# A change to a kernel

A Trainium2 kernel in raw Bass. Each change is traced through the code before it is run; then its result is given, and at the end why.

## The inputs

From the reference program:

~~~python
kernel_name = 'mk_decoder_preln_d1_seqx_r4_966d47'
~~~

The reference program's inputs, by name, type and shape:

~~~text
x: float32 [16, 256, 256]
ctx_768: float32 [16, 77, 192]
L0_attn_w_qkv: float32 [256, 768]
L0_attn_b_qkv: float32 [768]
L0_attn_w_proj: float32 [256, 256]
L0_attn_b_proj: float32 [256]
L0_attn_bias_table: float32 [225, 16]
L0_xattn_Wq: float32 [256, 1024]
L0_xattn_Wk: float32 [192, 1024]
L0_xattn_Wv: float32 [192, 1024]
L0_xattn_Wo: float32 [1024, 256]
L0_xattn_bo: float32 [256]
L0_ffn_router_w: float32 [256, 8]
L0_ffn_router_b: float32 [8]
L0_ffn_w1: float32 [8, 256, 2048]
L0_ffn_b1: float32 [8, 2048]
L0_ffn_w2: float32 [8, 1024, 256]
L0_ffn_b2: float32 [8, 256]
~~~

## The kernel

This version passes the check below. Parts that the changes do not touch are left out, as marked.

~~~python
from contextlib import ExitStack
import concourse.bass as bass
from concourse import mybir
F32 = mybir.dt.float32
F32R = mybir.dt.float32r
BF16 = mybir.dt.bfloat16
I32 = mybir.dt.int32
U32 = mybir.dt.uint32
ALU = mybir.AluOpType
ACT = mybir.ActivationFunctionType
X = mybir.AxisListType.X
P = 128
B, N, C = 16, 256, 256
KC = C // P
WS, SHIFT = 8, 4
# ... lines 16 to 19 left out
CTX, CTXD = 77, 192
GB = 4
NG = B // GB
BLK = N // WS
E, HID = 8, 1024
HC = HID // P
ET = 256
NT = B * N // ET + E - 1
TT = B * N // P
SCATTERED = 2 * 16
REGION = B * N + ET
EPS = 1e-5
A_ORDER = (["NM", "S0", "S1", "S2", "S3", "S4", "S5", "O0", "S6", "S7", "O1", "O2", "O3"]
           + ["XN2'", "Q0'", "Q1'", "XN3", "Q2'", "Q3'"])
D_ORDER = ([f"PV{v}" for v in range(8)] + ["PROJ'", "X2", "MAX0'", "MAX1'", "MAX2'", "MAX3'", "LOG"]
           + ["MAX4'", "MAX5'", "RANK", "MAX6'", "MAX7'"])
PAIRS = B // 2
A_FIRST = (["CTX.0"] + [f"{name}.{i + (name == 'CTX')}" for i in range(PAIRS)
                        for name in ("CTX", "K0", "K1", "K2", "V0", "V1", "V2", "V3") if name != "CTX" or i + 1 < PAIRS]
           + ["XN2'", "Q0'", "Q1'", "Q2'", "Q3'"])
D_FIRST = ["PROJ'"] + [f"MAX{m}'" for m in range(8)]
A_BANKS, D_BANKS = 4, 2
# ... lines 42 to 48 stand in the diff
def at(order, first, banks, name, j, b, last=False):
    if isinstance(j, int) and j < 0:
        return first.index(name), first.index(name) % banks
# ... lines 52 to 55 left out
        self.eng, self.sem, self.before, self.per_turn, self.turn, self.n = eng, sem, 0, 0, 0, 0
    def loop(self, turn, per_turn):
        self.before, self.n, self.turn, self.per_turn = self.before + self.n, 0, turn, per_turn
    def after_loop(self, turns):
        self.before, self.turn, self.per_turn = self.before + turns * self.per_turn, 0, 0
# ... lines 61 to 63 left out
    def done(self, ins):
        ins.then_inc(self.sem, 1)
        self.n += 1
        self.eng.wait_ge(self.sem, self.turn * self.per_turn + (self.before + self.n))
def then(eng, ins, sem, value):
    ins.then_inc(sem, 1)
    eng.wait_ge(sem, value)
def decoder_layer(nc, x, ctx_768, w_qkv, b_qkv, w_proj, b_proj, bias_table, Wq, Wk, Wv, Wo, bo,
                  router_w, router_b, w1, b1, w2, b2, out):
    tokens = nc.dram_tensor("tokens", (B * N, 2 * C), F32, kind="Internal").ap()
    ids = nc.dram_tensor("ids", (E * REGION, 1), I32, kind="Internal").ap()
    k_cols = nc.dram_tensor("k_cols", (B, P, CH * CTX), F32, kind="Internal").ap()
    v_rows = nc.dram_tensor("v_rows", (B, CTX, INNER), F32, kind="Internal").ap()
    b1_cols = nc.dram_tensor("b1_cols", (E, P, 2 * HC), F32, kind="Internal").ap()
    def half_of(ap, j, half):
        rows = ap[bass.ds(j, 1)].rearrange("a (k r) c -> r (a k) c", r=WS)
        return rows[SHIFT:WS] if half == 0 else rows[0:SHIFT]
    with ExitStack() as whole:
        def keep(name, shape, dt=F32):
            return whole.enter_context(nc.sbuf_tensor(name, shape, dt))
        ident = keep("ident", [P, P])
        identb = keep("identb", [P, P], BF16)
        staged = keep("staged", [P, 3, HC * C])
        counts = keep("counts", [P, E])
        e_less_8 = keep("e_less_8", [P, E])
        b1_stored = whole.enter_context(nc.semaphore("b1_stored"))
        tokens_stored = [whole.enter_context(nc.semaphore(f"tokens_stored{i}")) for i in range(2)]
        scattered = whole.enter_context(nc.semaphore("scattered"))
        w_in = [whole.enter_context(nc.semaphore(f"w_in{i}")) for i in range(3)]
        trunk(nc, x, ctx_768, w_qkv, b_qkv, w_proj, b_proj, bias_table, Wq, Wk, Wv, Wo, bo, router_w, router_b, b1,
              w1, w2, half_of, tokens, tokens_stored, ids, scattered, ident, identb, staged, w_in, counts, e_less_8,
              b1_cols, b1_stored, k_cols, v_rows)
        experts(nc, w1, w2, b2, out, tokens, tokens_stored, ids, scattered, ident, staged, w_in, counts, e_less_8,
                b1_cols, b1_stored)
def trunk(nc, x, ctx_768, w_qkv, b_qkv, w_proj, b_proj, bias_table, Wq, Wk, Wv, Wo, bo, router_w, router_b, b1,
          w1, w2, half_of, tokens, tokens_stored, ids, scattered, ident, identb, staged, w_in, counts, e_less_8,
          b1_cols, b1_stored, k_cols, v_rows):
    x_flat = x.rearrange("b n c -> b (n c)")
    tokens_of = tokens.rearrange("(b n) c -> b n c", b=B)
    with ExitStack() as st:
        def sb(name, shape, dt=F32):
            return st.enter_context(nc.sbuf_tensor(name, shape, dt))
        def sem(name):
            return st.enter_context(nc.semaphore(name))
        psA = st.enter_context(nc.psum_tensor("psA", [P, A_BANKS, 512], F32))
        psD = st.enter_context(nc.psum_tensor("psD", [P, D_BANKS, 512], F32))
        psW = st.enter_context(nc.psum_tensor("psW", [P, 2, 512], F32))
# ... lines 111 to 123 left out
        half_exp = sb("half_exp", [P, WS])
        eps = sb("eps", [P, WS])
# ... lines 126 to 129 left out
        idle2 = sb("idle2", [P, 1])
# ... lines 131 to 136 left out
        probs = sb("probs", [P, WS, WS * H])
        red = sb("red", [P, WS * H])
        oT = sb("oT", [P, KC, GB, WS, BLK])
        xb = sb("xb", [P, 2, 2, C])
        ctx = sb("ctx", [P, B, CTXD])
        x1 = sb("x1", [P, 2, 2, C])
        xn = sb("xn", [P, 2, C])
        st2 = sb("st2", [P, 2, 2, 6])
# ... lines 145 to 150 stand in the diff
        qT = sb("qT", [P, CH, 2 * P])
        qTb = sb("qTb", [P, CH, 2 * P], BF16)
# ... lines 153 to 160 left out
        out_rows = sb("out_rows", [P, 2, 2, 2 * C])
        id_all = sb("id_all", [P, B, 2], I32)
        id_now = sb("id_now", [P, GB, 2], I32)
        no_id = sb("no_id", [P, E * REGION // P // 4], I32)
        first = sb("first", [P, 2])
# ... lines 166 to 172 stand in the diff
        upper = sb("upper", [P, P], BF16)
        ones = sb("ones", [P, P], BF16)
        region_row = sb("region_row", [P, E])
        lg = sb("lg", [P, 2, E])
        best = sb("best", [P, 2])
        cand = sb("cand", [P, 2, E])
        onehot = sb("onehot", [P, 2, E])
# ... lines 180 to 186 stand in the diff
        constants = sem("constants")
        xw_in = sem("xw_in")
# ... lines 189 to 195 left out
        shifted, exped, probs_ready = sem("shifted"), sem("exped"), sem("probs_ready")
        xb_biased, x1_biased = sem("xb_biased"), sem("x1_biased")
        var2, rstd2, normed2 = sem("var2"), sem("rstd2"), sem("normed2")
        var3, rstd3, normed3 = sem("var3"), sem("rstd3"), sem("normed3")
# ... lines 200 to 204 left out
        ids_cleared, id_ready = sem("ids_cleared"), sem("id_ready")
        N_WEIGHTS = 7 + WS
        block = st.enter_context(nc.Block())
        def A(name, j, b, last=False):
            return at(A_ORDER, A_FIRST, A_BANKS, name, j, b, last)
        def Dd(name, j, b, last=False):
# ... lines 211 to 215 left out
        def make_product(eng, tensor_tensor, n, i, query, probabilities, done):
            item = n * TMP_ITEMS + i
            eng.wait_ge(consumed, item + 1)
            if probabilities:
                a = qkv[:, :, 2 * C:3 * C].rearrange("p k (h d) -> p k h d", h=H)
                w = probs[:, :, query * H:(query + 1) * H].unsqueeze(3).to_broadcast([P, WS, H, D1])
# ... lines 222 to 226 left out
            done(tensor_tensor(o, a, w, ALU.mult))
        @block.sync
        def _(sp):
            def load_windows(n):
                seqs = x_flat[bass.ds(n * GB, GB)]
                windows = seqs.rearrange("a (w f) -> (a w) f", f=WS * C)
                sp.dma_start(xw[:, 0:SHIFT, :], windows[:, SHIFT * C:WS * C]).then_inc(xw_in, 16)
                for i in range(GB):
# ... lines 235 to 241 left out
            def load_keys(j):
                sp.dma_start(kT[:], k_cols[bass.ds(j, 1)].rearrange("a p (u k) -> (a p) u k", u=CH)).then_inc(k_in, 16)
            def load_values(j):
                sp.dma_start(vo[0:CTX, :, 0:D2], v_rows[bass.ds(j, 1)].rearrange("a k (h d) -> (a k) h d", h=H))\
# ... lines 246 to 255 left out
            for key in range(WS):
                row = 7 * (2 * WS - 1) + (WS - 1) - key
                sp.dma_start(relbias[:, key, :], bias_table[row:row + WS, :].rearrange("a h -> (a h)")
# ... lines 259 to 265 left out
            sp.dma_start(bo_b[:], bo.partition_broadcast(P)).then_inc(weights, 16)
            sp.dma_start(rw[:], router_w.rearrange("(k p) n -> p k n", p=P)).then_inc(weights, 16)
            sp.dma_start(rb_b[:], router_b.partition_broadcast(P)).then_inc(weights, 16)
# ... lines 269 to 271 left out
            for rows in ids.rearrange("(i p k) a -> i p (k a)", i=4, p=P):
# ... lines 273 to 283 left out
            def turn(g, more):
                if more:
                    sp.wait_ge(consumed, 2 + TMP_ITEMS * (g + 1))
                    load_windows(g + 1)
                for b in range(GB):
                    j = g * GB + b
                    if more or b < GB - 2:
                        sp.wait_ge(a_full, A("NM", j, b)[0] + 1)
                        load_tiles(j + 2, b)
                    if more or b < GB - 1:
# ... lines 294 to 306 left out
        def _(pool):
            s = Steps(pool, pool_step)
            def rstd(variance, ve, rs, k, ready, signal, value):
                pool.wait_ge(ready, value)
                s.done(nc.gpsimd.tensor_tensor(ve, variance, eps[:, 0:k], ALU.add))
                then(pool, nc.gpsimd.tensor_tensor(rs, ve, half_exp[:, 0:k], ALU.pow), signal, value)
            def rstd1_of(n):
                rstd(mv1[:, :, 1], ve1[:], rs1[:], WS, var1, rstd1, n + 1)
            s.done(nc.gpsimd.memset(ident[:], 0.0))
            s.done(nc.gpsimd.memset(identb[:], 0.0))
            for m in (ident, identb):
                nc.gpsimd.affine_select(out=m[:], in_=m[:], compare_op=ALU.not_equal, fill=1.0, base=0,
# ... lines 319 to 324 stand in the diff
            s.done(nc.gpsimd.memset(ctxT[:], 0.0))
            s.done(nc.gpsimd.memset(wk[CTXD - P:P, 1, :], 0.0))
# ... lines 327 to 335 left out
            for dst, step, first_value in ((e_less_8, 1, -E), (region_row, REGION, 0)):
                s.done(nc.gpsimd.iota(dst[:], pattern=[[step, E]], base=first_value, channel_multiplier=0,
# ... lines 338 to 344 stand in the diff
                s.done(nc.gpsimd.iota(id_all[32 * q:32 * (q + 1), :, :], pattern=[[N, B], [-SHIFT, 2]], base=q + SHIFT,
                                      channel_multiplier=WS))
            s.done(nc.gpsimd.memset(no_id[:], B * N))
            nc.gpsimd.memset(vo[:], 1.0).then_inc(constants, 1)
            pool.wait_ge(constants, 3)
            def product_of(n, i, query, probabilities):
                make_product(pool, nc.gpsimd.tensor_tensor, n, i, query, probabilities,
                             lambda ins: then(pool, ins, product, product_count(n, i)))
            def add_projection_bias(j, b, loads):
                pool.wait_ge(tile_in[b % 2], loads)
# ... lines 355 to 364 stand in the diff
                                                   bo_b[:].unsqueeze(1).to_broadcast([P, 2, C]), ALU.add),
                     x1_biased, j + 1)
            pool.wait_ge(weights, 16 * N_WEIGHTS)
            pool.wait_ge(wd_done, 1 + WD_ITEMS)
            for i in POOL_FIRST:
                product_of(0, i, i, False)
            pool.wait_ge(probs_ready, 1)
            for i in POOL_FIRST:
                product_of(0, WS + i, i, True)
# ... lines 374 to 423 stand in the diff
                s.turned()
            s.after_loop(NG - 1)
            turn(NG - 1, False)
        @block.scalar
        def _(act):
# ... lines 429 to 433 left out
            def window_turned(n, k):
                item = n * WA_ITEMS + k
                act.wait_ge(wa_full, item + 1)
                src = psW[:, k % 2, :]
                then(act, nc.scalar.activation(
                    xnT[:, :, 2 * k:2 * k + 2, :].rearrange("p k i w -> p i k w"),
                    src.rearrange("p (i k w) -> p i k w", i=2, k=KC), copy), wa_done, item + 3)
            def output_turned(n, k):
# ... lines 442 to 444 left out
                for i in range(2):
                    dst = oT[:, :, :, 2 * k + i, :]
                    src = ps[:, i].rearrange("p k (b w) -> p k b w", b=GB)
                    if 2 * k < SHIFT:
                        last = nc.scalar.activation(dst, src, copy)
                    else:
                        nc.scalar.activation(dst[:, :, :, 1:BLK], src[:, :, :, 0:BLK - 1], copy)
                        last = nc.scalar.activation(dst[:, :, :, 0:1], src[:, :, :, BLK - 1:BLK], copy)
                then(act, last, wa_done, item + 3)
            def full(name, j, b, last=False):
# ... lines 455 to 460 stand in the diff
            def pair_turned(i):
                ps, value = full(f"CTX.{i}", -1, -1)
                nc.scalar.activation(ctxT[:, i % 2, 0, :], ps[:, 0:2 * CTX], copy)
                then(act, nc.scalar.activation(ctxT[0:CTXD - P, i % 2, 1, :], ps[0:CTXD - P, 2 * CTX:4 * CTX], copy),
                     a_done, value)
            def pair_kept(i):
                if i >= 2:
                    act.wait_ge(pair_stored[i % 2], 32 * (i // 2))
                for n in range(3):
                    ps, value = full(f"K{n}.{i}", -1, -1)
                    us = slice(3 * n, min(3 * n + 3, CH))
                    k = us.stop - us.start
                    then(act, nc.scalar.activation(
                        k_pair[i % 2][:, :, us, :].rearrange("p s u k -> p u s k"),
                        ps[:, 0:k * 2 * CTX].rearrange("p (u s k) -> p u s k", u=k, s=2), copy), a_done, value)
                for n in range(4):
                    ps, value = full(f"V{n}.{i}", -1, -1)
                    last = nc.scalar.activation(v_pair[i % 2][0:CTX, n // 2, n % 2 * 512:(n % 2 + 1) * 512],
                                                ps[0:CTX, :], copy)
                    then(act, last, a_done, value)
# ... lines 481 to 487 left out
            def queries_kept(q, j, b):
                ps, value = full(f"Q{q}'", j, b)
                nc.scalar.activation(qTb[:, 2 * q:2 * q + 2, :].rearrange("p u n -> p (u n)"), ps, copy)
                then(act, nc.scalar.activation(qT[:, 2 * q:2 * q + 2, :].rearrange("p u n -> p (u n)"), ps, copy),
                     a_done, value)
            def output2_turned(m, j, b):
                ps, value = full(f"O{m}", j, b)
                then(act, nc.scalar.activation(o2T[:, 2 * m:2 * m + 2, :].rearrange("p u n -> p (u n)"), ps, copy),
                     a_done, value)
# ... lines 497 to 502 left out
            for i in range(PAIRS):
# ... lines 504 to 506 left out
                if i == PAIRS // 2 - 1:
                    act.wait_ge(shifted, 1)
                    then(act, nc.scalar.activation(probs[:], probs[:], ACT.Exp), exped, 1)
# ... lines 510 to 515 stand in the diff
            def turn(g, more):
                n = g + 1
                for b in range(GB):
                    j = g * GB + b
                    ps, value = full("NM", j, b)
                    then(act, nc.scalar.activation(nmT[0:H, :], ps[0:H, 0:P].bitcast(BF16), copy), a_done, value)
                    for u in range(CH):
# ... lines 523 to 534 stand in the diff
                    for k in range(4):
                        if more and b == 3:
                            output_turned(n, k)
                        if k in (0, 2):
# ... lines 539 to 548 stand in the diff
                        queries_kept(3, j, b)
            with act.Fori(0, NG - 1) as g:
                turn(g, True)
            turn(NG - 1, False)
        @block.vector
        def _(dve):
# ... lines 555 to 561 left out
            def norm1_stats(n):
                dve.wait_ge(xw_in, (n + 1) * 16 * (2 * GB + 2))
# ... lines 564 to 570 left out
            def norm1(n):
                dve.wait_ge(rstd1, n + 1)
                for i in range(WS):
                    ins = nc.vector.tensor_scalar(xw[:, i, :], xw[:, i, :], mv1[:, i, 0:1], rs1[:, i:i + 1],
                                                  ALU.subtract, ALU.mult)
                    if i % 2:
                        then(dve, ins, normed1, n * 4 + i // 2 + 1)
            def window_qkv(n, pair, part):
# ... lines 579 to 581 left out
                if part < 2:
                    ins = nc.vector.tensor_tensor(qkv[:, 2 * pair + part, 0:2 * C], ps, bqkv_b[:, 0:2 * C], ALU.add)
                else:
                    ins = nc.vector.tensor_tensor(qkv[:, 2 * pair:2 * pair + 2, 2 * C:3 * C],
                                                  ps.rearrange("p (i c) -> p i c", i=2),
                                                  bqkv_b[:, 2 * C:3 * C].unsqueeze(1).to_broadcast([P, 2, C]), ALU.add)
                then(dve, ins, wd_done, item + 2)
            def sum_scores(n, i):
                item = n * TMP_ITEMS + i
                if not isinstance(n, int) or i in POOL_FIRST:
                    dve.wait_ge(product, product_count(n, i))
                then(dve, nc.vector.tensor_reduce(probs[:, :, i * H:(i + 1) * H],
                                                  products[i % 2][:].rearrange("p k (h d) -> p k h d", h=H),
                                                  axis=X, op=ALU.add), consumed, item + 3)
            by_key = probs[:].rearrange("p k m -> p m k")
            def window_shift(n):
                s.done(nc.vector.scalar_tensor_tensor(probs[:], probs[:], D1 ** -0.5, relbias[:], ALU.mult, ALU.add))
                s.done(nc.vector.tensor_reduce(red[:], by_key, axis=X, op=ALU.max))
                then(dve, nc.vector.tensor_tensor(probs[:], probs[:],
                                                  red[:].unsqueeze(1).to_broadcast([P, WS, WS * H]), ALU.subtract), shifted, n + 1)
            def window_divide(n):
                dve.wait_ge(exped, n + 1)
                s.done(nc.vector.tensor_reduce(red[:], by_key, axis=X, op=ALU.add))
                s.done(nc.vector.reciprocal(red[:], red[:]))
                then(dve, nc.vector.tensor_tensor(probs[:], probs[:], red[:].unsqueeze(1).to_broadcast([P, WS, WS * H]),
                                                  ALU.mult), probs_ready, n + 1)
            def sum_values(n, i):
                item = n * TMP_ITEMS + WS + i
                t = products[i % 2]
                if not isinstance(n, int) or i in POOL_FIRST:
                    dve.wait_ge(product, product_count(n, WS + i))
                then(dve, nc.vector.tensor_reduce(qkv[:, i, 0:C], t[:].rearrange("p k c -> p c k"), axis=X, op=ALU.add),
                     consumed, item + 3)
# ... lines 615 to 618 left out
            def start_sequence(j, b):
                ps, value = full("PROJ'", j, b)
                dve.wait_ge(xb_biased, j + 2)
                mine = x1[:, (b + 1) % 2]
                then(dve, nc.vector.tensor_tensor(mine.rearrange("p k c -> p (k c)"), ps,
                                                  xb[:, (b + 1) % 2].rearrange("p k c -> p (k c)"), ALU.add), d_done, value)
                for half in range(2):
                    ins = nc.vector.bn_stats(st2[:, 0, half, :], mine[:, half, :])
                s.done(ins)
                carry_waits()
                for half in range(2):
                    ins = nc.vector.bn_aggr(mv2[:, 0, half, :], st2[:, 0, half, :])
                then(dve, ins, var2, j + 2)
            def maxima(m, j, b):
                for t in range(2):
                    ps, value = full(f"MAX{2 * m + t}'", j, b)
# ... lines 635 to 646 stand in the diff
            for k in range(WD_ITEMS):
                window_qkv(0, k // 3, k % 3)
            dve.wait_ge(constants, 3)
            dve.wait_ge(weights, 16 * N_WEIGHTS)
            for i in range(WS):
                if i not in POOL_FIRST:
                    make_product(dve, nc.vector.tensor_tensor, 0, i, i, False, s.done)
                sum_scores(0, i)
            window_shift(0)
            window_divide(0)
            for i in range(WS):
                if i not in POOL_FIRST:
# ... lines 659 to 676 stand in the diff
                        sum_scores(n, 0)
# ... lines 678 to 688 stand in the diff
                        if u >= 4 and u % 2 == 0:
                            dve.wait_ge(a_full, A(f"O{u // 2 - 2}", j, b)[0] + 1)
                        s.done(nc.vector.reciprocal(rden[:], ps[:, :, D2]))
                        then(dve, nc.vector.tensor_tensor(
                            o2[:, u // 2 % 2, u % 2, :].rearrange("p (h d) -> p h d", h=4),
                            ps[:, :, 0:D2], rden[:].unsqueeze(2).to_broadcast([P, 4, D2]), ALU.mult), d_done, value)
                        if more and b == 0 and u == 0:
                            norm1(n)
# ... lines 697 to 717 stand in the diff
                    for half in range(2):
                        ins = nc.vector.bn_stats(st2[:, 1, half, :], mine[:, half, :])
                    s.done(ins)
                    carry_waits()
# ... lines 722 to 732 stand in the diff
                    dve.wait_ge(scattered, j * SCATTERED + SCATTERED)
                    item, bank = Dd("LOG", j, b, last)
                    dve.wait_ge(d_full, item + 1)
                    tt, reduce = nc.vector.tensor_tensor, nc.vector.tensor_reduce
                    then(dve, tt(lg[:], psD[:, bank, 0:2 * E].rearrange("p (k e) -> p k e", k=2),
                                 rb_b[:].unsqueeze(1).to_broadcast([P, 2, E]), ALU.add), d_done, item + D_BANKS + 1)
                    over_experts = [P, 2, E]
                    s.done(reduce(best[:], lg[:], axis=X, op=ALU.max))
                    s.done(tt(cand[:], lg[:], best[:].unsqueeze(2).to_broadcast(over_experts), ALU.is_equal))
                    s.done(tt(cand[:], cand[:], e_less_8[:].unsqueeze(1).to_broadcast(over_experts), ALU.mult))
                    s.done(reduce(first[:], cand[:], axis=X, op=ALU.min))
                    s.done(tt(onehot[:], e_less_8[:].unsqueeze(1).to_broadcast(over_experts),
                              first[:].unsqueeze(2).to_broadcast(over_experts), ALU.is_equal))
# ... lines 746 to 750 left out
                    s.done(tt(rank[:], psD[:, bank, 0:2 * E].rearrange("p (k e) -> p k e", k=2),
                              counts[:].unsqueeze(1).to_broadcast(over_experts), ALU.add))
                    then(dve, tt(counts[:], counts[:], psD[:, bank, 2 * E:3 * E], ALU.add), d_done, item + D_BANKS + 1)
                    if not last:
                        maxima(3, j, b)
# ... lines 756 to 762 stand in the diff
                s.turned()
            s.after_loop(NG - 1)
            turn(NG - 1, False)
        @block.tensor
        def _(pe):
# ... lines 768 to 787 left out
            def window_qkv(n, pair, part):
# ... lines 789 to 795 left out
                for i in ([2 * pair + part] if part < 2 else [2 * pair, 2 * pair + 1]):
                    cols = slice(0, 2 * C) if part < 2 else slice(2 * C, 3 * C)
                    dst = psW[:, k % 2, :] if part < 2 else psW[:, k % 2, (i % 2) * C:(i % 2 + 1) * C]
                    for c in range(KC):
                        ins = mm(dst, xnT[:, c, i, :], wqkv[:, c, cols], start=c == 0, stop=c == KC - 1)
                ins.then_inc(wd_full, 1)
            def output_turn(n, k):
                pe.wait_ge(consumed, 2 + n * TMP_ITEMS + WS + 2 * k + 2)
                if k < 2:
                    pe.wait_ge(wd_done, (n + 1) * WD_ITEMS + k)
                else:
                    pe.wait_ge(wa_done, n * WA_ITEMS + 4 + k + 1)
                for i in range(2):
                    for c in range(KC):
                        ins = nc.tensor.transpose(psW[:, k % 2, (i * KC + c) * P:(i * KC + c + 1) * P],
                                                  qkv[:, 2 * k + i, c * P:(c + 1) * P], ident[:])
                ins.then_inc(wa_full, 1)
            def project(j, b, group):
                q = (b + 1) % GB
# ... lines 815 to 867 left out
            def turn_normed(src, name, j, b, ready, value, last=False):
                pe.wait_ge(ready, value)
                ps = freeA(name, j, b, last)
                for c in range(KC):
                    for half in range(2):
                        ins = nc.tensor.transpose(ps[:, (c * 2 + half) * P:(c * 2 + half + 1) * P],
                                                  src[:, half, c * P:(c + 1) * P], ident[:])
                ins.then_inc(a_full, 1)
# ... lines 876 to 892 left out
            for k in range(4):
                output_turn(0, k)
            project(-1, -1, 0)
            turn_normed(xn, "XN2'", -1, -1, normed2, 1)
# ... lines 897 to 901 left out
            def turn(g, more):
                n = g + 1
                for b in range(GB):
                    j = g * GB + b
# ... lines 906 to 941 left out
                    last = not more and b == GB - 1
# ... lines 943 to 954 left out
                    for v in range(8):
                        values(v)
                        if more and b == 0 and v > 2:
                            window_qkv(n, *QKV_PARTS[v][0])
                        if more and b == 0 and v in (1, 2):
                            window_turn(n, 2 * v - 2)
# ... lines 961 to 973 stand in the diff
                    ps = freeD("X2", j, b, last)
                    for half in range(2):
                        for u in range(CH):
                            if half == 0 and u % 2 == 0:
# ... lines 978 to 986 stand in the diff
                    turn_normed(out_rows[:, b % 2, :, 0:C], "XN3", j, b, normed3, j + 1, last)
                    if not last:
# ... lines 989 to 1013 left out
def experts(nc, w1, w2, b2, out, tokens, tokens_stored, ids, scattered, ident, staged, w_in, counts, e_less_8,
# ... lines 1015 to 1019 left out
    with ExitStack() as st:
        def sb(name, shape, dt=F32):
            return st.enter_context(nc.sbuf_tensor(name, shape, dt))
        def sem(name):
            return st.enter_context(nc.semaphore(name))
        psH = st.enter_context(nc.psum_tensor("psH", [P, 2 * PAIR, 2, ET], F32))
        psY = st.enter_context(nc.psum_tensor("psY", [P, 2, 512], F32))
        psT = st.enter_context(nc.psum_tensor("psT", [P, KC, ET], F32))
        NX = NT - E
        NK = B * N // ET - 1
# ... lines 1030 to 1067 left out
        block = st.enter_context(nc.Block())
# ... lines 1069 to 1078 left out
        def _(sp):
            def expert(t):
                return sp.value_load(tile_ei[0:1, bass.ds(t, 1)], min_val=0, max_val=E - 1)
            def load_piece(t, e, i, wait=True):
                if wait:
                    sp.wait_ge(w_split[i], t)
                if i < KC:
                    src = w1[bass.ds(e, 1), i * P:(i + 1) * P, :].rearrange("a p n -> p (a n)")
                    sp.dma_start(staged[:, i, :], src).then_inc(w_in[i], 16)
                else:
                    src = w2[bass.ds(e, 1)].rearrange("a (k p) n -> p (a k) n", p=P)
                    sp.dma_start(staged[:, i, :].rearrange("p (k n) -> p k n", k=HC), src).then_inc(w_in[i], 16)
            def load_bias(e, par):
                sp.dma_start(b2s[:, par, :], b2[bass.ds(e, 1), :].rearrange("a c -> (a c)").partition_broadcast(P))\
                    .then_inc(bias_in[par], 16)
                sp.dma_start(b1s[:, par, :], b1_cols[bass.ds(e, 1)].rearrange("a p c -> (a p) c"))\
                    .then_inc(bias_in[par], 16)
# ... lines 1096 to 1102 stand in the diff
            load_bias(0, 0)
            load_bias(1, 1)
            for i in range(PIECES):
# ... lines 1106 to 1109 left out
            def tile(t, slot, turn):
# ... lines 1111 to 1120 left out
                if exists(t + 4):
                    sp.wait_ge(y_stored[par], (turn * 2 + slot // 2) * 32 + 64)
                    row = sp.value_load(tile_rowi[0:1, bass.ds(t + 4, 1)], min_val=0, max_val=E * REGION - ET)
                    load_ids(row, slot)
# ... lines 1125 to 1128 left out
        def _(pool):
            s = Steps(pool, pool_step)
            def carry_waits(i):
                nc.gpsimd.tensor_tensor(idle[:, i:i + 1], e_less_8[:, 0:1], e_less_8[:, 0:1], ALU.add)
            def gather(slot, turn, first=None):
# ... lines 1134 to 1136 left out
                for half in range(2):
                    nc.gpsimd.indirect_dma_start(
                        out=xs[:, slot, half, :], out_offset=None, in_=tokens[:, :],
                        in_offset=bass.IndirectOffsetOnAxis(ap=ids_now[:, slot, half:half + 1], axis=0),
                        bounds_check=B * N - 1, oob_is_err=False).then_inc(xs_in[slot], 16)
            def bias_x2(t, slot, turn):
                pool.wait_ge(xs_in[slot], turn * 32 + 32)
                pool.wait_ge(bias_in[slot % 2], (turn * 2 + slot // 2) * 32 + 32)
                nc.gpsimd.tensor_tensor(xs[:, slot, :, C:2 * C], xs[:, slot, :, C:2 * C],
                                        b2s[:, slot % 2:slot % 2 + 1, :].to_broadcast([P, 2, C]), ALU.add)\
                    .then_inc(x2_biased, 1)
            def scatter(t, slot):
                pool.wait_ge(y_done, t + 2)
                carry_waits(1)
                for half in range(2):
                    nc.gpsimd.indirect_dma_start(
                        out=out.rearrange("b n c -> (b n) c"),
                        out_offset=bass.IndirectOffsetOnAxis(ap=ids_now[:, slot, half:half + 1], axis=0),
                        in_=ys[:, slot % 2, half, :], in_offset=None,
                        bounds_check=B * N - 1, oob_is_err=False).then_inc(y_stored[slot % 2], 16)
            pool.wait_ge(tokens_stored[0], 32 * (B // 2 + 1))
            pool.wait_ge(tokens_stored[1], 32 * (B // 2 + 1))
# ... lines 1159 to 1165 left out
            for dst, step in ((k_tiles, ET), (extra_no, 1), (region_row, REGION)):
                s.done(nc.gpsimd.iota(dst[:], pattern=[[step, dst.shape[1]]], base=ET if dst is k_tiles else 0,
# ... lines 1168 to 1178 left out
        def _(dve):
            s = Steps(dve, vec_step)
            tt, reduce = nc.vector.tensor_tensor, nc.vector.tensor_reduce
            def over_experts(ap, n=NX):
                return ap.unsqueeze(2).to_broadcast([P, n, E])
            def over(ap, n=NX):
                return ap.unsqueeze(1).to_broadcast([P, n, E])
            def locate():
                dve.wait_ge(pool_step, 3)
                s.done(tt(cmp[:], counts[:].unsqueeze(2).to_broadcast([P, E, NK]),
# ... lines 1189 to 1218 left out
            def low_tokens(t, par):
                dve.wait_ge(x_high, t + 1)
                tt(xlow[:, par], psT[:], xhigh[:, par].bitcast(F32), ALU.subtract).then_inc(x_split, 1)
# ... lines 1222 to 1229 left out
            def gate_low(t, q):
                item = t * PAIRS_HID + q
                dve.wait_ge(g_high, item + 1)
                tt(glow[:, q], gated[:, q % 2], ghigh[:, q].bitcast(F32), ALU.subtract).then_inc(g_split, 1)
            def finish(t, slot, turn):
# ... lines 1235 to 1237 left out
                tt(ys[:, slot % 2], psY[:, :, 0:C], xs[:, slot, :, C:2 * C], ALU.add).then_inc(y_done, 1)
# ... lines 1239 to 1270 left out
        def _(act):
# ... lines 1272 to 1277 left out
            def sigmoids(t, par, q, uses):
# ... lines 1279 to 1283 left out
                for c in range(PAIR):
                    k = HC + q * PAIR + c
                    ins = nc.scalar.activation(sig[:, q % 2, c, :], psH[:, q % 2 * PAIR + c, 1, :], ACT.Sigmoid,
                                               bias=b1s[:, par, k:k + 1])
# ... lines 1288 to 1395 left out
~~~

## The check

Each version is built for the chip and then run in the instruction-level simulator with its race detector on. The run must end, and the outputs must be finite and agree with the reference within bounds. A version can fail by a data race, a semaphore race, a deadlock, NaN or inf, wrong values, a read of memory that it has not written, or a refusal by the build. The simulator fills memory that was never written with NaN and refuses most reads of bytes that still belong to an earlier tile.

## Change 1, to the kernel above

~~~diff
--- before.py
+++ after.py
@@ -42,7 +42,7 @@
 assert GB * len(A_ORDER) % A_BANKS == 0 and GB * len(D_ORDER) % D_BANKS == 0
 WA_ITEMS, WD_ITEMS = 8, 12
 TMP_ITEMS = 2 * WS
-POOL_STEPS, VEC_STEPS = 9, 81
+POOL_STEPS, VEC_STEPS = 25, 81
 QKV_PARTS = {v: [(k // 3, k % 3) for k in ks] for v, ks in
              {2: [0], 3: [1, 2], 4: [3, 4], 5: [5, 6], 6: [7, 8], 7: [9, 10, 11]}.items()}
 POOL_FIRST = (1, 3, 5, 7)
@@ -145,6 +145,8 @@
         mv2 = sb("mv2", [P, 2, 2, 2])
         ve2 = sb("ve2", [P, 2, 2])
         rs2 = sb("rs2", [P, 2, 2])
+        nb2 = sb("nb2", [P, 2, 2])
+        zeros = sb("zeros", [P, 2])
         xT = sb("xT", [P, KC, 2 * P])
         xT3 = sb("xT3", [P, KC, 2 * P])
         ctxT = sb("ctxT", [P, 2, KC, 2 * CTX])
@@ -166,7 +168,7 @@
         b1rows = o2[:, 0, 0, 0:P]
         b1T = sb("b1T", [P, E, 2 * HC])
         o2T = sb("o2T", [P, CH, N])
-        trash = sb("trash", [P, 4])
+        trash = sb("trash", [P, 8])
         k_pair = [t[:, 0:2 * CH * CTX].rearrange("p (s u k) -> p s u k", s=2, u=CH) for t in
                   (qT[:].rearrange("p u n -> p (u n)"), out_rows[:].rearrange("p i k c -> p (i k c)"))]
         v_pair = [pT[:].rearrange("p (s a) n -> p s (a n)", s=2), o2T[:].rearrange("p (s a) n -> p s (a n)", s=2)]
@@ -180,7 +182,7 @@
         onehotb = sb("onehotb", [P, 2, E], BF16)
         rank = sb("rank", [P, 2, E])
         row = sb("row", [P, 2])
-        rowi = sb("rowi", [P, 2], U32)
+        rowi = sb("rowi", [P, 2, 2], U32)
         weights = sem("weights")
         onehot_ready, routed = sem("onehot_ready"), sem("routed")
         pool_step, act_step, vec_step = sem("pool_step"), sem("act_step"), sem("vec_step")
@@ -319,6 +321,7 @@
                                         pattern=[[-1, P]], channel_multiplier=1).then_inc(constants, 1)
             s.done(nc.gpsimd.memset(half_exp[:], -0.5))
             s.done(nc.gpsimd.memset(eps[:], EPS))
+            s.done(nc.gpsimd.memset(zeros[:], 0.0))
             s.done(nc.gpsimd.memset(head_row[:], 0.0))
             s.done(nc.gpsimd.affine_select(out=head_row[:], in_=head_row[:], compare_op=ALU.not_equal, fill=1.0,
                                            base=0, pattern=[[-1, H], [0, CTX]], channel_multiplier=1))
@@ -338,7 +341,8 @@
                                       allow_small_or_imprecise_dtypes=True))
             s.done(nc.gpsimd.memset(counts[:], 0.0))
             for i in range(2):
-                nc.gpsimd.dma_start(lg[0:1, i, :], router_b.unsqueeze(0)).then_inc(scattered, 16)
+                for k in (4 + 2 * i, 5 + 2 * i):
+                    nc.gpsimd.dma_start(trash[0:1, k:k + 1], bo[k:k + 1].unsqueeze(0)).then_inc(scattered, 16)
                 for k in (2 * i, 2 * i + 1):
                     nc.gpsimd.dma_start(trash[0:1, k:k + 1], bo[k:k + 1].unsqueeze(0)).then_inc(tokens_stored[i], 16)
             for q in range(P // 32):
@@ -355,10 +359,16 @@
                 then(pool, nc.gpsimd.tensor_tensor(xb[:, b % 2], xb[:, b % 2],
                                                    bproj_b[:].unsqueeze(1).to_broadcast([P, 2, C]), ALU.add),
                      xb_biased, j + 1)
+            def scale_and_shift(i, ready, signal, value):
+                pool.wait_ge(ready, value)
+                s.done(nc.gpsimd.tensor_tensor(ve2[:, i], mv2[:, i, :, 1], eps[:, 0:2], ALU.add))
+                s.done(nc.gpsimd.tensor_tensor(rs2[:, i], ve2[:, i], half_exp[:, 0:2], ALU.pow))
+                s.done(nc.gpsimd.tensor_tensor(nb2[:, i], mv2[:, i, :, 0], rs2[:, i], ALU.mult))
+                then(pool, nc.gpsimd.tensor_tensor(nb2[:, i], zeros[:], nb2[:, i], ALU.subtract), signal, value)
             def norm2(j):
-                rstd(mv2[:, 0, :, 1], ve2[:, 0], rs2[:, 0], 2, var2, rstd2, j + 1)
+                scale_and_shift(0, var2, rstd2, j + 1)
             def norm3(j):
-                rstd(mv2[:, 1, :, 1], ve2[:, 1], rs2[:, 1], 2, var3, rstd3, j + 1)
+                scale_and_shift(1, var3, rstd3, j + 1)
             def bias_x1(j, b):
                 pool.wait_ge(normed2, j + 1)
                 then(pool, nc.gpsimd.tensor_tensor(x1[:, b % 2], x1[:, b % 2],
@@ -374,50 +384,60 @@
             add_projection_bias(0, 0, 32)
             norm2(0)
             pool.wait_ge(ids_cleared, 64)
+            def scatter_ids(j, b):
+                pool.wait_ge(routed, j + 1)
+                then(pool, nc.gpsimd.tensor_copy(id_now[:, b, :],
+                                                 id_all[:, bass.ds(j, 1), :].rearrange("p a k -> p (a k)")),
+                     id_ready, j + 1)
+                nc.gpsimd.tensor_tensor(idle2[:], eps[:, 0:1], eps[:, 0:1], ALU.add)
+                for half in range(2):
+                    nc.gpsimd.indirect_dma_start(
+                        out=ids[:, :], out_offset=bass.IndirectOffsetOnAxis(ap=rowi[:, b % 2, half:half + 1], axis=0),
+                        in_=id_now[:, b, half:half + 1], in_offset=None).then_inc(scattered, 16)
             def turn(g, more):
                 n = g + 1
                 for b in range(GB):
                     j = g * GB + b
                     last = not more and b == GB - 1
-                    bias_x1(j, b)
-                    if not last:
-                        add_projection_bias(j + 1, b + 1, (g * 2 + (b + 1) // 2 + 1) * 32)
                     if more and b == 0:
                         rstd1_of(n)
                     if more and b == 1:
-                        for i in range(1, 6):
+                        scatter_ids(j - 1, b - 1)
+                        for i in range(2, 6):
                             product_of(n, i, i, False)
                     if more and b == 2:
-                        for i in range(7, WS):
-                            product_of(n, i, i, False)
+                        product_of(n, 7, 7, False)
+                        scatter_ids(j - 1, b - 1)
                         pool.wait_ge(probs_ready, n + 1)
                         for i in range(2):
                             product_of(n, WS + i, i, True)
                     if more and b == 3:
-                        for i in range(2, WS):
+                        product_of(n, WS + 3, 3, True)
+                        scatter_ids(j - 1, b - 1)
+                        for i in range(4, WS):
                             product_of(n, WS + i, i, True)
+                    if not more and b > 0:
+                        scatter_ids(j - 1, b - 1)
+                    bias_x1(j, b)
                     if not last:
+                        add_projection_bias(j + 1, b + 1, (g * 2 + (b + 1) // 2 + 1) * 32)
                         norm2(j + 1)
-                    norm3(j)
                     if more and b == 0:
                         pool.wait_ge(wd_done, 1 + WD_ITEMS * (n + 1))
-                        product_of(n, 0, 0, False)
+                        for i in range(2):
+                            product_of(n, i, i, False)
                     if more and b == 1:
                         product_of(n, 6, 6, False)
+                    if more and b == 2:
+                        product_of(n, WS + 2, 2, True)
+                    norm3(j)
                     pool.wait_ge(normed3, j + 1)
                     nc.gpsimd.tensor_tensor(idle2[:], eps[:, 0:1], eps[:, 0:1], ALU.add)
                     for half in range(2):
                         nc.gpsimd.dma_start(half_of(tokens_of, j, half), out_rows[:, b % 2, half, :])\
                             .then_inc(tokens_stored[b % 2], 16)
-                    pool.wait_ge(routed, j + 1)
-                    then(pool, nc.gpsimd.tensor_copy(id_now[:, b, :],
-                                                     id_all[:, bass.ds(j, 1), :].rearrange("p a k -> p (a k)")),
-                         id_ready, j + 1)
-                    nc.gpsimd.tensor_tensor(idle2[:], eps[:, 0:1], eps[:, 0:1], ALU.add)
-                    for half in range(2):
-                        nc.gpsimd.indirect_dma_start(
-                            out=ids[:, :], out_offset=bass.IndirectOffsetOnAxis(ap=rowi[:, half:half + 1], axis=0),
-                            in_=id_now[:, b, half:half + 1], in_offset=None).then_inc(scattered, 16)
+                    if b == GB - 1:
+                        scatter_ids(j, b)
             with pool.Fori(0, NG - 1) as g:
                 s.loop(g, POOL_STEPS)
                 turn(g, True)
@@ -455,6 +475,16 @@
                 item, bank = A(name, j, b, last)
                 act.wait_ge(a_full, item + 1)
                 return psA[:, bank, :], item + A_BANKS + 1
+            def normalise(dst, src, i, ready, signal, value):
+                act.wait_ge(ready, value)
+                for half in range(2):
+                    ins = nc.scalar.activation(dst[:, half, :], src[:, half, :], ACT.Identity,
+                                               bias=nb2[:, i, half:half + 1], scale=rs2[:, i, half:half + 1])
+                then(act, ins, signal, value)
+            def norm2(j, b):
+                normalise(xn, x1[:, b % 2], 0, rstd2, normed2, j + 1)
+            def norm3(j, b):
+                normalise(out_rows[:, b % 2, :, 0:C], out_rows[:, b % 2, :, C:2 * C], 1, rstd3, normed3, j + 1)
             def normed_turned(name, dst, j, b, last=False):
                 ps, value = full(name, j, b, last)
                 then(act, nc.scalar.activation(dst[:].rearrange("p k n -> p (k n)"), ps, copy), a_done, value)
@@ -510,6 +540,7 @@
             for k in range(4):
                 output_turned(0, k)
             round_keys(0)
+            norm2(0, 0)
             normed_turned("XN2'", xT, -1, -1)
             for q in range(4):
                 queries_kept(q, -1, -1)
@@ -523,12 +554,12 @@
                         ps, value = full(f"S{u}", j, b)
                         then(act, nc.scalar.activation(pT[0:CTX, u % 4, :], ps[0:CTX, :], ACT.Exp, scale=D2 ** -0.5),
                              a_done, value)
-                        if more and b == 2 and u == 3:
-                            act.wait_ge(shifted, n + 1)
-                            then(act, nc.scalar.activation(probs[:], probs[:], ACT.Exp), exped, n + 1)
                         if more and b == 0 and u in (3, 5):
                             window_turned(n, u - 3)
                             window_turned(n, u - 2)
+                        if more and b == 2 and u == 5:
+                            act.wait_ge(shifted, n + 1)
+                            then(act, nc.scalar.activation(probs[:], probs[:], ACT.Exp), exped, n + 1)
                         if u == 5:
                             output2_turned(0, j, b)
                     last = not more and b == GB - 1
@@ -539,10 +570,12 @@
                             output2_turned(1 + k // 2, j, b)
                     output2_turned(3, j, b)
                     if not last:
+                        norm2(j + 1, b + 1)
                         round_keys(j + 1)
                         normed_turned("XN2'", xT, j, b)
                         queries_kept(0, j, b)
                         queries_kept(1, j, b)
+                    norm3(j, b)
                     normed_turned("XN3", xT3, j, b, last)
                     if not last:
                         queries_kept(2, j, b)
@@ -635,12 +668,6 @@
                     then(dve, nc.vector.tensor_reduce(
                         nm[:, t, 4 * m:4 * m + 4], ps[:, 0:4 * CTX].rearrange("p (h k) -> p h k", h=4),
                         axis=X, op=ALU.max, negate=True), d_done, value)
-            def norm2(j, b):
-                dve.wait_ge(rstd2, j + 1)
-                for half in range(2):
-                    ins = nc.vector.tensor_scalar(xn[:, half, :], x1[:, b % 2, half, :], mv2[:, 0, half, 0:1],
-                                                  rs2[:, 0, half:half + 1], ALU.subtract, ALU.mult)
-                then(dve, ins, normed2, j + 1)
             norm1_stats(0)
             norm1(0)
             dve.wait_ge(qkv_weights, 32)
@@ -659,18 +686,12 @@
                     make_product(dve, nc.vector.tensor_tensor, 0, WS + i, i, True, s.done)
                 sum_values(0, i)
             start_sequence(-1, -1)
-            norm2(0, 0)
             for m in range(4):
                 maxima(m, -1, -1)
             def turn(g, more):
                 n = g + 1
                 for b in range(GB):
                     j = g * GB + b
-                    if more and b == 2:
-                        sum_scores(n, 5)
-                    if more and b == 3:
-                        sum_values(n, 0)
-                        sum_values(n, 1)
                     if more and b == 0:
                         norm1_stats(n)
                     if more and b == 1:
@@ -678,11 +699,8 @@
                         sum_scores(n, 1)
                     if more and b == 2:
                         sum_scores(n, 6)
-                        sum_scores(n, 7)
-                        window_shift(n)
                     if more and b == 3:
                         sum_values(n, 2)
-                        sum_values(n, 3)
                     for u in range(CH):
                         ps, value = full(f"PV{u}", j, b)
                         ps = ps.rearrange("p (h c) -> p h c", h=4)
@@ -697,21 +715,24 @@
                         if more and b == 0 and u >= 2:
                             for part in QKV_PARTS[u]:
                                 window_qkv(n, *part)
-                        if more and b == 1 and u in (1, 3, 5):
+                        if more and b == 1 and u % 2:
                             sum_scores(n, 2 + u // 2)
-                        if more and b == 2 and u == 2:
+                        if more and b == 2 and u == 0:
+                            sum_scores(n, 7)
+                            window_shift(n)
+                        if more and b == 2 and u == 3:
                             window_divide(n)
-                        if more and b == 3 and u in (1, 3, 4, 6):
-                            sum_values(n, {1: 4, 3: 5, 4: 6, 6: 7}[u])
+                        if more and b == 2 and u >= 6:
+                            sum_values(n, u - 6)
+                        if more and b == 3 and u in (1, 2, 4, 5, 7):
+                            sum_values(n, {1: 3, 2: 4, 4: 5, 5: 6, 7: 7}[u])
                     last = not more and b == GB - 1
                     if not last:
                         start_sequence(j, b)
-                        norm2(j + 1, b + 1)
                     ps, value = full("X2", j, b, last)
                     dve.wait_ge(x1_biased, j + 1)
                     dve.wait_ge(tokens_stored[b % 2], (g * 2 + b // 2) * 32 + 32)
                     mine = out_rows[:, b % 2, :, C:2 * C]
-                    xn3 = out_rows[:, b % 2, :, 0:C]
                     then(dve, nc.vector.tensor_tensor(mine, ps.rearrange("p (k c) -> p k c", k=2), x1[:, b % 2], ALU.add),
                          d_done, value)
                     carry_waits()
@@ -722,11 +743,6 @@
                     for half in range(2):
                         ins = nc.vector.bn_aggr(mv2[:, 1, half, :], st2[:, 1, half, :])
                     then(dve, ins, var3, j + 1)
-                    dve.wait_ge(rstd3, j + 1)
-                    for half in range(2):
-                        ins = nc.vector.tensor_scalar(xn3[:, half, :], mine[:, half, :], mv2[:, 1, half, 0:1],
-                                                      rs2[:, 1, half:half + 1], ALU.subtract, ALU.mult)
-                    then(dve, ins, normed3, j + 1)
                     if not last:
                         maxima(0, j, b)
                         maxima(1, j, b)
@@ -756,7 +772,7 @@
                     s.done(tt(rank[:], rank[:], region_row[:].unsqueeze(1).to_broadcast(over_experts), ALU.add))
                     s.done(tt(rank[:], rank[:], onehot[:], ALU.mult))
                     s.done(reduce(row[:], rank[:], axis=X, op=ALU.add))
-                    then(dve, nc.vector.tensor_copy(rowi[:], row[:]), routed, j + 1)
+                    then(dve, nc.vector.tensor_copy(rowi[:, b % 2], row[:]), routed, j + 1)
             with dve.Fori(0, NG - 1) as g:
                 s.loop(g, VEC_STEPS)
                 turn(g, True)
@@ -961,13 +977,15 @@
                             window_turn(n, 2 * v - 1)
                         if v in (1, 3):
                             scores(v // 2 + 2)
-                        if more and b == 3 and v >= 4:
+                        if more and b == 3 and v >= 4 and v != 7:
                             output_turn(n, v - 4)
                         if v in (2, 4, 6):
                             turn_output2(v // 2 - 1)
                         if more and b == 0 and v >= 2:
                             for part in QKV_PARTS[v][v > 2:]:
                                 window_qkv(n, *part)
+                    if more and b == 3:
+                        output_turn(n, 3)
                     if not last:
                         project(j, b, g if b < GB - 1 else g + 1)
                     turn_output2(3)
@@ -978,9 +996,10 @@
                                 take_a(f"O{u // 2}", j, b)
                             ins = mm(ps[:, half * C:(half + 1) * C], o2T[:, u, half * P:(half + 1) * P], wo[:, u, :],
                                      start=u == 0, stop=u == CH - 1)
+                        if half == 0 and not last:
+                            turn_normed(xn, "XN2'", j, b, normed2, j + 2)
                     ins.then_inc(d_full, 1)
                     if not last:
-                        turn_normed(xn, "XN2'", j, b, normed2, j + 2)
                         queries(0, j, b)
                         queries(1, j, b)
                         scores_for_max(0, j, b)
@@ -1096,7 +1115,7 @@
             def load_ids(row, slot):
                 sp.dma_start(ids_now[:, slot, :], ids[bass.ds(row, ET), :].rearrange("(p k) a -> p (k a)", k=2))\
                     .then_inc(ids_in[slot], 16)
-            sp.wait_ge(scattered, SCATTERED * (B + 1))
+            sp.wait_ge(scattered, SCATTERED * (B + 2))
             for t in range(DEPTH):
                 load_ids(t * REGION, t)
             sp.wait_ge(b1_stored, 16)
~~~

### Trace

1. The hunks, in order.
   - `POOL_STEPS` goes from 9 to 25, `VEC_STEPS` stays 81.
   - New SBUF `nb2` [P,2,2] and `zeros` [P,2]. `trash` widens to 8 and `rowi` becomes [P,2,2].
   - Pool: memset of `zeros`. The two priming DMAs on `scattered` become four, into `trash` columns 4-7.
   - Pool: `scale_and_shift` replaces `rstd` for norms 2 and 3. `scatter_ids` is split out and delayed by one sequence, and products are re-placed.
   - ACT: `norm2`/`norm3` as Identity activations. The window exp moves from u == 3 to u == 5.
   - DVE: both normalisations are removed, sums are moved, and `rowi[:, b % 2]` is written.
   - PE: `output_turn(n, 3)` moves after the v loop, and XN2' moves between the halves of X2.
   - Experts: the final wait becomes `SCATTERED * (B + 2)`.

2. Does 25 match? Each `scale_and_shift` has three `s.done`; two per sequence times four is 24, and `rstd1_of` adds one at b == 0, so 25. The removed DVE norms used `then`, not `s.done`, so 81 stands. The count closes.

3. Operands: `nb2` and `rs2` columns are [P,1] SBUF fp32 pointer operands, which the Trainium skill allows an ACTIVATE for bias and scale. `zeros` is set before the loop through `s.done`. `nb2 = 0 - mean*rstd` gives `x*rstd - mean*rstd`, the same value as before. Legal, and written before read.

4. Can ACT's norm2 race with buffer reuse? `xn` for j+1 is written after ACT evacuated XN2' of the previous sequence, which PE's transposes signalled, so PE has finished reading. Pool's `bias_x1(j)` waits `normed2 >= j+1` before altering x1. `rs2`/`nb2` slot 0 is rewritten after that same wait. Slot 1 is rewritten after `pool.wait_ge(normed3, j + 1)`. The `out_rows` half that ACT writes follows DVE's `tokens_stored` wait through var3 and rstd3. Closed.

5. Does the re-placed product schedule hang? `make_product` waits `consumed >= item + 1`; with the count starting at 2, item i needs items up to i-2.
   - b = 0: Pool makes 0 and 1 after `wd_done`, whose last part DVE does by u = 7.
   - b = 1: products 2-5 need sums 0-3; DVE sums 2, 3, 4, 5 at u = 1, 3, 5, 7. Product 6 needs sum 4.
   - b = 2: product 7 needs sum 5, done in b = 1. DVE sums 7 and shifts at u = 0, then divides at u = 3, waiting for `exped`. ACT does the exp after S5, before O0; A_ORDER has S5 ahead of O0, and PE issues `scores(2)` at v = 1, so DVE's wait at u = 3 is served. Values 0 and 1 are summed at u = 6, 7.
   - b = 3: value 2 before the loop, then 3-7; value product 7 needs sum 5, at u = 4.
   No cycle appears.

6. PE and ACT order at b = 3: PE does turns 0 and O1, then 1, 2 and O2, then 3. ACT does `output_turned(0)`, O1, 1, 2, O2, 3. They agree. XN2' between the X2 halves follows O3, taken at u = 6 of half 0, and its `normed2` comes from PROJ' through DVE, Pool and ACT, none of which needs X2 first. Closes.

7. Is every id scattered exactly once? In a `more` turn b = 1, 2, 3 scatter j-1, and b == 3 also scatters j; that is four. The last turn does the same by `not more and b > 0`. Total on `scattered` is 64 + 16*32 = 576 = 32*18, the experts' wait. Final total agrees.

8. Which increments meet DVE's mid-way wait `dve.wait_ge(scattered, j * SCATTERED + SCATTERED)`, unchanged while priming doubled? For j = 0 it waits 32. Four priming DMAs carry 16 each, 64 in all, with no wait on `scattered` between them in the printed lines. Whether a mixture of their partial increments may reach 32 is left open here. Previously the total outstanding was exactly 32.

9. A middle trip, j = 2: the wait is 96 = 64 + 32, intended to mean that scatter 0, the last reader of `rowi[:, 0]`, has finished. Is scatter 1 still unissued then? Pool issues it in turn j = 2 before `norm3(2)`. DVE's LOG needs XN3, hence `normed3`, hence that `norm3(2)`. So scatter 1 has always been issued before this wait is meant to pass.

10. Was scatter 0 forced to finish before scatter 1 was issued? `scatter_ids(1)` waits `routed >= 2`, which follows DVE's j = 1 wait of 64. That value is only the priming. Nothing waits for scatter 0 in between, so 16 from each of scatters 0 and 1, or other partial counts, may make 96. At j = 4 the wait 160 intends scatters 0-2 while scatter 3, issued at the end of turn 3, is out too. The last, j = 15, is alike: 512 with scatters 13 and 14 both out.

11. Does one Pool queue order these completions? The Trainium skill's DMA page says DMAs through the same engine are not ordered on completion, and that two in-flight DMAs sharing one semaphore let a later one's increments fill the earlier one's count; it asks for one semaphore per in-flight slot. `tokens_stored[b % 2]` and `y_stored[slot % 2]` have that form. `scattered` is single, though `rowi` now has two slots.

12. Consequence: the wait does not prove that scatter j-2 has read `rowi[:, b % 2]` before `tensor_copy(rowi[:, b % 2], row[:])`. The same ambiguity thus also makes a possible data race on `rowi`. `id_now` has four slots and is freed through the same chain.

13. Weighing: counts, step totals, engine legality and the product schedule hold. The one fault is the single `scattered` semaphore, waited at partial values while a later DMA's increments are in flight. It is present at j = 2, at the first `rowi` reuse. The forecast is a semaphore race first, with the `rowi` overwrite as the data-race form of the same fault. Passing remains possible only if the detector takes one Pool queue's DMAs as completing in order.

Verdict before the run: it fails with a semaphore race (chance of passing: 17 in 100).

### Result

The version failed with a semaphore race.

~~~text
SemaphoreRace: DVE (I-3140) waits for semaphore $103 scattered >= 96, which can be met by Pool (I-566) (incremented it to 80), Pool (I-569) (incremented it to 96) and also by Pool (I-678) (incremented it to 112), Pool (I-681) (incremented it to 128): on hardware the wait may pass after either.
~~~

## Trying a fix

Step 10 found it: in the message Pool's I-566 and I-569, to 80 and 96, are scatter 0, and I-678 and I-681, to 112 and 128, are scatter 1. DVE's `scattered >= 96` needs completions counted per `rowi` slot, hence one semaphore per parity.

~~~diff
--- before.py
+++ after.py
@@ -89,5 +89,5 @@
         b1_stored = whole.enter_context(nc.semaphore("b1_stored"))
         tokens_stored = [whole.enter_context(nc.semaphore(f"tokens_stored{i}")) for i in range(2)]
-        scattered = whole.enter_context(nc.semaphore("scattered"))
+        scattered = [whole.enter_context(nc.semaphore(f"scattered{i}")) for i in range(2)]
         w_in = [whole.enter_context(nc.semaphore(f"w_in{i}")) for i in range(3)]
         trunk(nc, x, ctx_768, w_qkv, b_qkv, w_proj, b_proj, bias_table, Wq, Wk, Wv, Wo, bo, router_w, router_b, b1,
@@ -343,5 +343,5 @@
             for i in range(2):
                 for k in (4 + 2 * i, 5 + 2 * i):
-                    nc.gpsimd.dma_start(trash[0:1, k:k + 1], bo[k:k + 1].unsqueeze(0)).then_inc(scattered, 16)
+                    nc.gpsimd.dma_start(trash[0:1, k:k + 1], bo[k:k + 1].unsqueeze(0)).then_inc(scattered[i], 16)
                 for k in (2 * i, 2 * i + 1):
                     nc.gpsimd.dma_start(trash[0:1, k:k + 1], bo[k:k + 1].unsqueeze(0)).then_inc(tokens_stored[i], 16)
@@ -394,5 +394,5 @@
                     nc.gpsimd.indirect_dma_start(
                         out=ids[:, :], out_offset=bass.IndirectOffsetOnAxis(ap=rowi[:, b % 2, half:half + 1], axis=0),
-                        in_=id_now[:, b, half:half + 1], in_offset=None).then_inc(scattered, 16)
+                        in_=id_now[:, b, half:half + 1], in_offset=None).then_inc(scattered[b % 2], 16)
             def turn(g, more):
                 n = g + 1
@@ -747,5 +747,5 @@
                         maxima(0, j, b)
                         maxima(1, j, b)
-                    dve.wait_ge(scattered, j * SCATTERED + SCATTERED)
+                    dve.wait_ge(scattered[b % 2], (g * 2 + b // 2) * SCATTERED + SCATTERED)
                     item, bank = Dd("LOG", j, b, last)
                     dve.wait_ge(d_full, item + 1)
@@ -1116,5 +1116,6 @@
                 sp.dma_start(ids_now[:, slot, :], ids[bass.ds(row, ET), :].rearrange("(p k) a -> p (k a)", k=2))\
                     .then_inc(ids_in[slot], 16)
-            sp.wait_ge(scattered, SCATTERED * (B + 2))
+            for i in range(2):
+                sp.wait_ge(scattered[i], SCATTERED * (B // 2 + 1))
             for t in range(DEPTH):
                 load_ids(t * REGION, t)
~~~

Each semaphore gets 32 from priming and 32 per scatter of its parity. DVE's wait for sequence j counts everything through scatter j-2; scatter j follows `routed`, hence the wait. Each parity ends at 288, which the experts await. The risks are a left-out use of `scattered` as one semaphore, and a race in the moved norms that this fault hid. The retraced norm chains close, so passing is likely. Chance of passing: 85 in 100.

The patched version passed the check.

The pass confirms that one count per parity ends the ambiguity, so the patch cures the fault; it was not run on a chip. Scatters j-1 and j-2 may still be in flight together, and the delayed `scatter_ids` stays, so nothing of the change is given up. The mapping of instruction numbers to scatters 0 and 1 rests on the totals. No run tested a hunk alone.

## Why change 1 failed

The deciding rule for DMA increments, which the message applies to a wait that its engine does not already know to be met: an increment that the wait does not count must be ordered after the wait, or after the increments that it counts. Before the change, with 32 of priming, each scatter followed its own sequence's `routed`, which DVE signals after the wait, so the wait counted everything issued until then.

By the DMA page the wait can pass early on a chip. Whether `rowi` would be overwritten too soon depends on when the scatter reads its offsets, which is not settled.

The trace in hindsight. Step 10 decided it; step 11 supplied the rule. Step 9 is false in its reason: "DVE's LOG needs XN3, hence `normed3`, hence that `norm3(2)`" does not order the `scattered` wait, which stands before `dve.wait_ge(d_full, item + 1)`. A wait that does is `x1_biased`, signalled by `bias_x1`, after scatter 1 on Pool; the conclusion stands. The doubt at j = 0, 32 of 64, was not what the message reported, though DVE issues that wait before the reported one, so it was accepted; the `rowi` data race of step 12 stays open for the failing version. The patched version has neither: its wait at j = 0 takes all 32 of its own semaphore, and later ones take every scatter of their `rowi` slot. Step 3's "the same value as before" holds in exact arithmetic only: subtracting `mean*rstd` from `x*rstd` rounds otherwise than multiplying `x - mean` by `rstd`. That played no part in the failure. Step 5 leaned on the left-out body of PE's `scores`.

To carry over. When a change lets a second DMA be issued before the first is waited for, check each wait on their shared semaphore that the waiting engine does not already know to be met: every increment that its value leaves out must be ordered after the wait, or after the increments that it counts. Where neither holds, as here, one semaphore per in-flight slot restores the order.
